# A change to a kernel

A Trainium2 kernel in Tile. Each change is traced through the code before it is run; then its result is given, and at the end why.

## The kernel

This version passes the check below. Parts that the changes do not touch are left out, as marked.

~~~python
import math
from contextlib import ExitStack
import concourse.bass as bass
import concourse.tile as tile
from concourse import mybir
from concourse.masks import make_identity
from concourse._compat import with_exitstack
F32 = mybir.dt.float32
BF16 = mybir.dt.bfloat16
I32 = mybir.dt.int32
AF = mybir.ActivationFunctionType
ALU = mybir.AluOpType
AX = mybir.AxisListType
PSUM = bass.MemoryType.PSUM
DRAM = bass.MemoryType.DRAM
P = 128
D = 256
EPS = 1e-5
JH = 13
J0 = 4
JC = 9
WC = 512
DI = 512
NG = DI // P
DS = 16
DTR = 16
DA = 64
BIG = 40.0
TOP_P = 0.9
NEG = -1e30
SEG = 128
RP0, RPT = 6, 6
UNDER = 24.0
HUGE = 1e38
J3 = 5
DL = 3
KC = 416
@with_exitstack
def gnn_kernel(ctx: ExitStack, tc: tile.TileContext, n: int, a: dict, out: bass.AP):
    nc = tc.nc
    nt = -(-n // P)
    npad = nt * P
    consts = ctx.enter_context(tc.tile_pool(name="consts", bufs=1))
    keep = ctx.enter_context(tc.tile_pool(name="keep", bufs=1))
    small = ctx.enter_context(tc.tile_pool(name="small", bufs=4))
    ident = consts.tile([P, P], F32, name="ident")
    make_identity(nc, ident)
    eps_t = consts.tile([P, 1], F32, name="eps_t")
    nc.vector.memset(eps_t, EPS)
    rdeg = consts.tile([P, nt], F32, name="rdeg")
    X = keep.tile([P, nt, D], F32, name="X")
    F = keep.tile([P, nt, D + 1], F32, name="F")
    col = keep.tile([P, nt, 2], F32, name="col")
    def load(pool, name):
        t = pool.tile(list(a[name].shape), F32, name=name)
        nc.sync.dma_start(t, a[name])
        return t
    def load_row(pool, name):
        src = a[name]
        t = pool.tile([P, D], F32, name=name)
        nc.sync.dma_start(t, bass.AP(tensor=src.tensor, offset=src.offset, ap=[[0, P], [1, D]]))
        return t
    def rstd_of(dst, var):
        std = small.tile([P, var.shape[1]], F32, name="std")
        nc.scalar.activation(std, var, AF.Sqrt, bias=eps_t)
        nc.vector.reciprocal(dst, std)
    def stats(mv, y):
        st = small.tile([P, 6], F32, name="bnst")
        nc.vector.bn_stats(st, y)
        nc.vector.bn_aggr(mv, st)
    def standardize(dst, y, mean, rstd):
        nc.vector.tensor_scalar(dst, y, mean, rstd, op0=ALU.subtract, op1=ALU.mult)
    def layernorm(dst, y):
        mv = small.tile([P, 2], F32, name="mv")
        stats(mv, y)
        rs = small.tile([P, 1], F32, name="rs")
        rstd_of(rs, mv[:, 1:2])
        standardize(dst, y, mv[:, 0:1], rs)
    def transposed(pool, psum, src, name):
        pt = psum.tile([P, D // P, P], F32, name="ps")
        for k in range(D // P):
            nc.tensor.transpose(pt[:, k, :], src[:, k * P:(k + 1) * P], ident)
        t = pool.tile([P, D // P, P], F32, name=name)
        nc.scalar.copy(t, pt)
        return t
    def aggregate(atp, psum, it, rhs, cols, jh=JH, source=None):
        acc = psum.tile([P, cols], F32, name="acc")
        for j0 in range(0, nt, jh):
            m = min(jh, nt - j0)
            if source is not None:
                nc.sync.dma_start(rhs[:, j0:j0 + m, :D], source[:, j0:j0 + m, :])
            at = atp.tile([P, jh, P], F32, name="at")
            nc.sync.dma_start(at[:, :m, :], a["adjT"][it][:, j0:j0 + m, :])
            for j in range(m):
                nc.tensor.matmul(acc, at[:, j, :], rhs[:, j0 + j, :],
                                 start=(j0 + j == 0), stop=(j0 + j == nt - 1))
        return acc
    def attend(pool, psum, w, rhs):
        acc = psum.tile([P, D], F32, name="acc")
        for j0 in range(0, nt, 4):
            m = min(4, nt - j0)
            pt = psum.tile([P, 4, P], F32, name="ps")
            for j in range(m):
                nc.tensor.transpose(pt[:, j, :], w[:, (j0 + j) * P:(j0 + j + 1) * P], ident)
            wt = pool.tile([P, 4, P], F32, name="wt", bufs=3)
# ... lines 106 to 110 left out
    wkq = [keep.tile([P, 2, 2 * DA], F32, name=f"wkq{h}") for h in range(2)]
    def projections(wpool, psum):
# ... lines 113 to 116 left out
        for k in range(2):
            pt = psum.tile([DA, P], F32, name="ps")
            nc.tensor.transpose(pt, w1[:, k, :], ident)
            wt = wpool.tile([DA, P], F32, name=f"w1t{k}")
            nc.scalar.copy(wt, pt)
            pw = psum.tile([P, DA], F32, name="ps")
            nc.tensor.matmul(pw, wt, w2, start=True, stop=True)
            for h in range(2):
                nc.scalar.copy(wkq[h][:, k, (1 - h) * DA:(2 - h) * DA], pw)
    with tc.tile_pool(name="l1b", bufs=1) as wpool, tc.tile_pool(name="l1at", bufs=2) as l1at:
        X0 = F[:, :, :D]
        with tc.tile_pool(name="l0", bufs=1) as pool, tc.tile_pool(name="l0w", bufs=2) as work, \
                tc.tile_pool(name="l0at", bufs=4) as atp, \
                tc.tile_pool(name="l0p", bufs=2, space=PSUM) as psum:
            xa = pool.tile([P, nt, D + 1], F32, name="xa")
            nc.vector.memset(xa[:, :, D:], 1.0)
            for it in range(nt):
                if it:
                    acc = aggregate(atp, psum, it, xa, D + 1)
                else:
                    acc = aggregate(atp, psum, it, xa, D + 1, J0, a["x"])
                    w0 = load(pool, "w0")
                xt = work.tile([P, D // P, P], F32, name="xt")
                nc.sync.dma_start(xt, a["xT"][:, :, it * P:(it + 1) * P])
                deg = small.tile([P, 1], F32, name="deg")
                nc.vector.tensor_scalar_add(deg, acc[:, D:D + 1], 1.0)
                nc.vector.reciprocal(rdeg[:, it:it + 1], deg)
                m = work.tile([P, D], F32, name="m")
                nc.vector.tensor_scalar_mul(m, acc[:, :D], rdeg[:, it:it + 1])
                mt = transposed(work, psum, m, "mt")
                po = psum.tile([P, D], F32, name="po")
# ... lines 148 to 150 left out
                y = work.tile([P, D], F32, name="y")
# ... lines 152 to 155 left out
        with tc.tile_pool(name="l1aw", bufs=1) as cwork, tc.tile_pool(name="l1c", bufs=2) as ch, \
                tc.tile_pool(name="l1t", bufs=3) as tmp, tc.tile_pool(name="l1s", bufs=2) as work, \
                tc.tile_pool(name="l1y", bufs=1, space=PSUM) as ypsum, \
                tc.tile_pool(name="l1p", bufs=2, space=PSUM) as psum, \
                tc.tile_pool(name="l1q", bufs=1, space=PSUM) as cpsum:
            def scratch():
                return tmp.tile([P, NG, 3 + WC], F32, name="t")
            gw = load(wpool, "gcn_w")
            w_dt = wpool.tile([6 * DS + DTR, DI], F32, name="w_dt")
# ... lines 165 to 167 left out
            def by_channel(name):
                t = wpool.tile([P, D // P], F32, name=name)
                nc.sync.dma_start(t, bass.AP(tensor=a[name].tensor, offset=a[name].offset, ap=[[1, P], [P, D // P]]))
                return t
# ... lines 172 to 176 left out
            carry = wpool.tile([P, DS, NG], F32, name="carry")
            nc.vector.memset(carry, 0.0)
            last = wpool.tile([P, NG, 3], F32, name="last")
            nc.vector.memset(last, 0.0)
            BC = 2 * DS
            w_sp = wpool.tile([P, NG, 3 * BC + DTR], F32, name="w_sp")
            nc.sync.dma_start(w_dt[3 * BC:, :], a["w_dt"])
            three = wpool.tile([3 * BC, BC], BF16, name="three")
# ... lines 185 to 188 left out
            wg = wpool.tile([P, 2, D + 2], F32, name="wg")
# ... lines 190 to 197 left out
            mhalf = wpool.tile([P, 4], F32, name="mhalf")
            nc.vector.memset(mhalf, -0.5)
            ends = []
            while not ends or ends[-1] < npad:
                prev = ends[-1] if ends else 0
                ends.append(min(npad, prev + min(WC, (len(ends) + 1) * P)))
            nch = len(ends)
            starts = [0] + ends[:-1]
            hTs, us, szs, splits = {}, {}, {}, {}
            def power(rs, var):
                nc.gpsimd.tensor_scalar(rs, var, EPS, None, op0=ALU.add)
                nc.gpsimd.tensor_tensor(rs, rs, mhalf[:, :var.shape[1]], op=ALU.pow)
            def convolve():
                rest = []
                full = 0
                for it in range(nt):
                    cb = cpsum.tile([P, 2, D], F32, name="cb")
                    acc, tp = cb[:, 0, :], cb[:, 1, :]
                    for j in range(nt):
                        if j % JC == 0:
                            m = min(JC, nt - j)
                            at = l1at.tile([P, JC, P], F32, name="at")
# ... lines 220 to 225 left out
                    m = cwork.tile([P, D], F32, name="m")
# ... lines 227 to 233 left out
                    mt = cwork.tile([P, D], F32, name="m")
                    nc.scalar.copy(mt, tp)
                    for k in range(2):
                        nc.tensor.matmul(acc, mt[:, k * P:(k + 1) * P], gw[:, k, :], start=(k == 0), stop=False)
                    nc.tensor.matmul(acc, one, gb, start=False, stop=True)
                    h = cwork.tile([P, D], F32, name="hn")
                    nc.scalar.activation(h, acc, AF.Relu)
                    rs = small.tile([P, 1], F32, name="rs")
                    nb = small.tile([P, 1], F32, name="nb")
                    def measure(h=h, rs=rs, nb=nb):
                        mv = small.tile([P, 2], F32, name="mv")
                        stats(mv, h)
                        power(rs, mv[:, 1:2])
                        nc.gpsimd.tensor_scalar(nb, mv[:, 0:1], rs, -1.0, op0=ALU.mult, op1=ALU.mult)
                    def norm(h=h, rs=rs, nb=nb):
                        tc.keep_in_program_order(nc.scalar.activation(h, h, AF.Identity, scale=rs, bias=nb))
                    def turn(it=it, h=h):
                        c = next(x for x in range(nch) if it * P < ends[x])
                        i = it * P - starts[c]
                        if i == 0:
                            hTs[c] = ch.tile([P, D // P, WC], F32, name="hT")
                        pt = psum.tile([P, WC], F32, name="ps")
                        for k in range(2):
                            nc.tensor.transpose(pt[:, k * P:(k + 1) * P], h[:, k * P:(k + 1) * P], ident)
                        for k in range(2):
                            nc.scalar.activation(hTs[c][:, k, i:i + P], pt[:, k * P:(k + 1) * P], AF.Identity,
                                                 scale=g1[:, k:k + 1], bias=b1[:, k:k + 1])
# ... lines 261 to 272 left out
            def pump(steps=1, tiles=0):
                nonlocal done
                while steps > 0 or done < min(tiles, nt):
                    t = next(stream, None)
                    if t is None:
                        return values()
                    done, steps = t, steps - 1
            def values():
# ... lines 281 to 285 left out
                pt = psum.tile([P, WC], F32, name="ps")
                for k in range(2):
                    nc.tensor.transpose(pt[:, k * P:(k + 1) * P], X[:, it, k * P:(k + 1) * P], ident)
                xt = cwork.tile([P, D], F32, name="m")
                nc.scalar.copy(xt, pt[:, :D])
                po = psum.tile([P, WC], F32, name="ps")
# ... lines 292 to 297 left out
            def project(c, g, w):
                ps = psum.tile([P, WC], F32, name="ps")
                for k in range(2):
                    nc.tensor.matmul(ps[:, :w], w_in[:, k, g * P:(g + 1) * P], hTs[c][:, k, :w],
                                     start=(k == 0), stop=(k == 1))
                return ps[:, :w]
            def head(c):
                w = ends[c] - starts[c]
                xc = scratch()
                nc.gpsimd.tensor_copy(xc[:, :, :3], last)
                u = us[c] = ch.tile([P, NG, WC], F32, name="u", bufs=1)[:, :, :w]
                for g in range(NG + 1):
# ... lines 310 to 318 left out
                    if g < NG:
                        yield None
                nc.gpsimd.tensor_copy(last, xc[:, :, w:w + 3])
                yield None
                nc.scalar.activation(u, u, AF.Silu)
                ps = psum.tile([P, WC], F32, name="ps")
# ... lines 325 to 327 left out
                parts = splits[c] = ch.tile([3 * BC, WC], BF16, name="parts")[:, :w]
# ... lines 329 to 337 left out
                for g in range(NG):
                    ps = psum.tile([P, WC], F32, name="ps")
                    nc.tensor.matmul(ps[:, :w], w_dt[3 * BC:, g * P:(g + 1) * P], left[3 * BC:],
                                     start=True, stop=True)
                    nc.scalar.activation(v[:, g, :], ps[:, :w], AF.Identity, bias=b_dt[:, g:g + 1])
                    nc.scalar.activation(e[:, g, :], ps[:, :w], AF.Abs, bias=b_dt[:, g:g + 1])
# ... lines 344 to 354 left out
                dt = ch.tile([P, NG, WC], F32, name="dt", bufs=1)[:, :, :w]
                nc.vector.scalar_tensor_tensor(dt, v, 0.0, e1, op0=ALU.max, op1=ALU.add)
                du = ch.tile([P, NG, WC], F32, name="du", bufs=1)[:, :, :w]
# ... lines 358 to 361 left out
            def gate_input(c, g):
                w = us[c].shape[2]
                if g == 0:
                    szs[c] = ch.tile([P, NG, WC], F32, name="sz", bufs=1)[:, :, :w]
                nc.scalar.copy(szs[c][:, g, :], project(c, NG + g, w))
            dAs, dbs = ([cwork.tile([P, NG * (1 + WC)], F32, name=f"{x}{i}") for i in range(2)] for x in ("dA", "db"))
            def by_group(t, w):
                return t[:, :NG * (1 + w)].rearrange("p (g w) -> p g w", g=NG)
            def row(c, s):
                parts = splits[c]
                w = parts.shape[1]
                pb = psum.tile([P, WC], F32, name="ps")[:, :w]
                with tc.high_priority():
                    nc.tensor.matmul(pb, three[:, s:s + 1].to_broadcast([3 * BC, P]), parts, start=True, stop=True)
                B = work.tile([P, 1, WC], F32, name="row", bufs=2)[:, :, :w]
                with tc.high_priority():
                    nc.scalar.copy(B[:, 0, :], pb)
                return B
            def decay(x, s):
                c, dt, du = x
                w = dt.shape[2]
                dA, db = (by_group(x[s % 2], w) for x in (dAs, dbs))
                if s < 2 and (c == 0 or w != ends[c - 1] - starts[c - 1]):
                    nc.gpsimd.memset(dA[:, :, 0:1], 0.0)
                nc.gpsimd.tensor_copy(db[:, :, 0], carry[:, s, :])
                for g in range(NG):
                    nc.scalar.activation(dA[:, g, 1:], dt[:, g, :], AF.Exp, scale=A[:, g, s:s + 1])
            def feed(x, s, B):
                du = x[2]
                w = du.shape[2]
                nc.vector.tensor_mul(by_group(dbs[s % 2], w)[:, :, 1:], du, B.to_broadcast([P, NG, w]))
            def scan(x, s):
                w = x[2].shape[2]
                h = work.tile([P, NG * (1 + WC)], F32, name="h")
                m = NG * (1 + w)
                nc.vector.tensor_tensor_scan(h[:, :m], dAs[s % 2][:, :m], dbs[s % 2][:, :m],
                                             initial=0.0, op0=ALU.mult, op1=ALU.add)
                h = by_group(h, w)
                nc.gpsimd.tensor_copy(carry[:, s, :], h[:, :, w])
                return h[:, :, 1:]
            def reader(x, s):
                parts = splits[x[0]]
                w = parts.shape[1]
                C = cpsum.tile([P, 1, WC], F32, name="C")[:, :, :w]
                nc.tensor.matmul(C[:, 0, :], three[:, DS + s:DS + s + 1].to_broadcast([3 * BC, P]), parts,
                                 start=True, stop=True)
                return C
            def gate(c, ys):
                sz = szs[c]
                for g in range(NG):
                    nc.vector.tensor_mul(sz[:, g, :], ys[g][:, :sz.shape[2]], sz[:, g, :])
            def back(c):
                sz = szs[c]
                m = sz.shape[2] // P
                mv = small.tile([P, WC // P, 2], F32, name="mvc")
                for i in range(m):
                    it = starts[c] // P + i
                    po = psum.tile([P, WC], F32, name="ps")[:, :D]
# ... lines 420 to 422 left out
                    nc.vector.tensor_add(X[:, it, :], X0[:, it, :], po)
                    stats(mv[:, i, :], X[:, it, :])
                rs = small.tile([P, WC // P], F32, name="rsc")
                power(rs[:, :m], mv[:, :m, 1])
                nb = small.tile([P, WC // P], F32, name="nbc")
                nc.gpsimd.tensor_tensor(nb[:, :m], mv[:, :m, 0], rs[:, :m], op=ALU.mult)
                nc.gpsimd.tensor_scalar(nb[:, :m], nb[:, :m], -1.0, None, op0=ALU.mult)
                yield
                for i in range(m):
                    it = starts[c] // P + i
                    x = nc.scalar.activation(X[:, it, :], X[:, it, :], AF.Identity, scale=rs[:, i:i + 1], bias=nb[:, i:i + 1])
                    if i == 0:
                        tc.keep_in_program_order(x)
# ... lines 436 to 447 left out
            C = reader(x, 0)
            ys = ahead = None
            for c in range(nch):
                w = us[c].shape[2]
                for s in range(DS):
# ... lines 453 to 467 left out
                    if nxt:
                        C = reader(*nxt)
                    if s == 0:
                        ys = [ypsum.tile([P, WC], F32, name=f"y{g}") for g in range(NG)]
                        for g in range(NG):
                            nc.tensor.matmul(ys[g][:, :w], ident, us[c][:, g, :], start=True, stop=False)
                    for g in range(NG):
                        nc.tensor.matmul(ys[g][:, :w], ident, h[:, g, :], start=False, stop=(s == DS - 1))
                    if s == 0 and c:
                        tail = back(c - 1)
                    if s in (0, 4) and c:
                        next(tail)
                    if 2 <= s < 2 + NG:
                        gate_input(c, s - 2)
                    if s == 8:
                        nc.scalar.activation(szs[c], szs[c], AF.Silu)
                    if c or s % 4 < 3:
                        pump()
                    if DS - 13 <= s < DS - 1 and c + 1 < nch:
                        if s == DS - 13:
                            pump(steps=0, tiles=ends[c + 1] // P)
                            ahead = head(c + 1)
                        y = next(ahead)
                if c + 1 < nch:
                    x = y
# ... lines 493 to 495 left out
            while valued < nt:
                values()
    half = nt // 2 * P
    nseg = npad // SEG
    with tc.tile_pool(name="l3", bufs=1) as pool, tc.tile_pool(name="l3d", bufs=1, space=DRAM) as dram:
        kT = [pool.tile([2 * DA, half], F32, name=f"kT{p}") for p in range(2)]
        qd = [dram.tile([nt, 2 * DA, P], F32, name=f"qd{p}") for p in range(2)]
        mhalf = pool.tile([P, 1], F32, name="mhalf")
        nc.vector.memset(mhalf, -0.5)
        def power(rs, mv):
            nc.gpsimd.tensor_scalar(rs, mv[:, 1:2], EPS, None, op0=ALU.add)
            nc.gpsimd.tensor_tensor(rs, rs, mhalf, op=ALU.pow)
        def key_and_query(work, ps, p, it, xt):
            h, j = divmod(it * P, half)
            for k in range(2):
                nc.tensor.matmul(ps, wkq[h][:, k, :], xt[:, k, :], start=(k == 0), stop=(k == 1))
            key, query = (slice(x * DA, (x + 1) * DA) for x in (h, 1 - h))
            nc.scalar.copy(kT[p][key, j:j + P], ps[key, :])
            q = work.tile([2 * DA, P], F32, name="q")
            nc.scalar.copy(q[query, :], ps[query, :])
            for x in (0, DA):
                nc.sync.dma_start(qd[p][it, x:x + DA, :], q[query, :])
        def layer2_any():
            with tc.tile_pool(name="l2", bufs=1) as pool, tc.tile_pool(name="l2w", bufs=2) as work, \
                    tc.tile_pool(name="l2p", bufs=3, space=PSUM) as psum:
                wg = load(pool, "gat_w")
                asr, ads = (load_row(pool, x) for x in ("attn_src", "attn_dst"))
                H = F[:, :, :D]
                src = pool.tile([P, npad], F32, name="src")
                mv_all = pool.tile([P, nt, 2], F32, name="mv_all")
                rs_all = pool.tile([P, nt], F32, name="rs_all")
                for it in range(nt):
                    xt = transposed(work, psum, X[:, it, :], "xt")
                    po = psum.tile([P, D], F32, name="acc")
# ... lines 530 to 532 left out
                    for k, v in enumerate((asr, ads)):
                        scr = work.tile([P, D], F32, name="scr")
                        nc.vector.scalar_tensor_tensor(scr, H[:, it, :], 1.0, v, op0=ALU.mult, op1=ALU.mult,
                                                       accum_out=col[:, it, k:k + 1])
                for j0 in range(0, nt, 4):
                    m = min(4, nt - j0)
                    pt = psum.tile([P, 4, P], F32, name="ps")
# ... lines 540 to 542 left out
                for it in range(nt):
                    ad = work.tile([P, n], F32, name="ad", bufs=1)
                    nc.sync.dma_start(ad, a["adj"][it * P:(it + 1) * P, :])
                    s = work.tile([P, npad], F32, name="s")
                    if npad > n:
                        nc.vector.memset(s[:, n:], 0.0)
                    sn = s[:, :n]
# ... lines 550 to 552 left out
                    neg = small.tile([P, 1], F32, name="neg")
# ... lines 554 to 556 left out
                    den = small.tile([P, 1], F32, name="den")
# ... lines 558 to 561 left out
                    o = work.tile([P, D], F32, name="o")
                    nc.vector.tensor_scalar_mul(o, acc, den)
                    ex = work.tile([P, D], F32, name="ex")
# ... lines 565 to 572 left out
                for it in range(nt):
                    xt = transposed(work, psum, X[:, it, :], "xt")
                    key_and_query(work, psum.tile([P, P], F32, name="ps"), 0, it, xt)
        with tc.tile_pool(name="l2c", bufs=1) as cpool:
            fit = cpool.tile([1, 1], I32, name="fit")
            with tc.tile_pool(name="l2a", bufs=1) as wpool, \
                    tc.tile_pool(name="l2p", bufs=3, space=PSUM) as psum:
                big = wpool.tile([P, nt, 2], F32, name="big")
                nc.scalar.activation(big, col, AF.Abs)
                m = wpool.tile([P, 2], F32, name="m")
                nc.vector.reduce_max(m, big.rearrange("p t k -> p k t"), axis=AX.X)
                pm = psum.tile([2, P], F32, name="ps")
                nc.tensor.transpose(pm, m, ident)
                m2 = wpool.tile([2, 1], F32, name="m2")
                nc.vector.reduce_max(m2, pm, axis=AX.X)
                one = wpool.tile([2, 1], F32, name="one")
                nc.vector.memset(one, 1.0)
                ps = psum.tile([1, 1], F32, name="ps")
                nc.tensor.matmul(ps, m2, one, start=True, stop=True)
                f = wpool.tile([1, 1], F32, name="f")
                nc.vector.tensor_scalar(f, ps, BIG, None, op0=ALU.is_le)
                nc.vector.tensor_copy(fit, f)
                q = cpool.tile([P, nt], F32, name="q")
                nc.scalar.activation(q, col[:, :, 0], AF.Exp, scale=0.8)
                eps = cpool.tile([P, nt], F32, name="eps")
                nc.scalar.activation(eps, col[:, :, 1], AF.Exp, scale=-1.0)
                nc.vector.tensor_scalar_mul(eps, eps, 1e-8)
                r = cpool.tile([P, npad], F32, name="r")
                for j0 in range(0, nt, 4):
                    m = min(4, nt - j0)
                    pt = psum.tile([P, 4, P], F32, name="ps")
# ... lines 604 to 607 left out
            def layer2():
                with tc.tile_pool(name="l2", bufs=1) as pool, tc.tile_pool(name="l2w", bufs=2) as work, \
                        tc.tile_pool(name="l2at", bufs=5) as atp, \
                        tc.tile_pool(name="l2p", bufs=3, space=PSUM) as psum:
                    def project(it):
                        xt = transposed(work, psum, X[:, it, :], "xt")
                        key_and_query(work, psum.tile([P, P], F32, name="ps"), 0, it, xt)
                    for it in range(nt):
                        acc = psum.tile([P, D + 1], F32, name="acc")
                        for j0 in range(0, nt, JH):
                            m = min(JH, nt - j0)
                            at = atp.tile([P, JH, P], F32, name="at")
                            nc.sync.dma_start(at[:, :m, :], a["adjT"][it][:, j0:j0 + m, :])
                            w = work.tile([P, JH, P], F32, name="w", bufs=1)
# ... lines 622 to 631 left out
                        den = small.tile([P, 1], F32, name="den")
                        nc.vector.tensor_add(den, acc[:, D:], eps[:, it:it + 1])
                        nc.vector.reciprocal(den, den)
                        ex = work.tile([P, D], F32, name="ex")
                        nc.vector.tensor_scalar(ex, acc[:, :D], den, 0.0, op0=ALU.mult, op1=ALU.min)
                        nc.scalar.activation(ex, ex, AF.Exp)
                        o = work.tile([P, D], F32, name="o")
# ... lines 639 to 641 left out
                        mv = small.tile([P, 2], F32, name="mv")
                        stats(mv, o)
                        rs = small.tile([P, 1], F32, name="rs")
                        power(rs, mv)
                        nc.gpsimd.tensor_scalar(X[:, it, :], o, mv[:, 0:1], rs, op0=ALU.subtract, op1=ALU.mult)
                    project(nt - 1)
            with tc.If(nc.values_load(fit[0:1, 0:1]) > 0) as small_scores:
# ... lines 649 to 651 left out
        sd = dram.tile([nt, P, D], F32, name="sd")
        u1, u2 = (load(pool, x) for x in ("U1", "U2"))
        g3, b3 = (load_row(pool, x) for x in ("ln3_g", "ln3_b"))
        ones = pool.tile([P, 8 * max(RP0, RPT)], F32, name="ones")
        nc.vector.memset(ones, 1.0)
        count = pool.tile([P, 8], F32, name="count")
        for k in range(8):
            nc.vector.memset(count[:, k:k + 1], k)
        valid = pool.tile([P, 1], F32, name="valid")
        if npad > n:
            nc.vector.reduce_sum(valid, ident[:, P - (npad - n):], axis=AX.X)
            nc.vector.tensor_scalar(valid, valid, -1.0, 1.0, op0=ALU.mult, op1=ALU.add)
        else:
            nc.vector.memset(valid, 1.0)
        Y = F[:, :, :D]
        G = pool.tile([P, nt, D], F32, name="G")
        tots, vs, kepts = ([pool.tile([P, nt], F32, name=f"{x}{p}") for p in range(2)] for x in ("tot", "v", "kept"))
        def in_order(op):
            return lambda *x, **k: tc.keep_in_program_order(op(*x, **k))
        def scores(work, psum, p, q, e):
            copy = in_order(nc.scalar.copy) if p else nc.scalar.copy
            if npad > n:
                nc.gpsimd.memset(e[:, n:], NEG)
            halves = e.rearrange("p (h c) -> p h c", h=2)
            for c0 in range(0, half, KC):
                pl = psum.tile([P, 2, 512], F32, name="sc", bufs=1)
                ws = [min(KC, n - c0 - h * half) for h in range(2)]
                with tc.high_priority():
                    for h, w in enumerate(ws):
                        k = slice(h * DA, (h + 1) * DA)
                        nc.tensor.matmul(pl[:, h, :w], q[k, :], kT[p][k, c0:c0 + w], start=True, stop=True)
                if ws[0] == ws[1]:
                    copy(halves[:, :, c0:c0 + ws[0]], pl[:, :, :ws[0]])
# ... lines 685 to 688 left out
        def aggregated(atp, psum, it, rhs, each=J3):
            acc = psum.tile([P, D], F32, name="acc")
            for j0 in range(0, nt, J3):
                m = min(J3, nt - j0)
                at = atp.tile([P, J3, P], F32, name="at")
                nc.sync.dma_start(at[:, :m, :], a["adjT"][it][:, j0:j0 + m, :])
                for j in range(m):
                    nc.tensor.matmul(acc, at[:, j, :], rhs[:, j0 + j, :],
                                     start=(j0 + j == 0), stop=(j0 + j == nt - 1))
                    if (j0 + j) % each == each - 1 or j0 + j == nt - 1:
                        yield None
            yield acc
        def diffused(work, atp, psum, p, it, out, each=J3):
            rd = rdeg[:, it:it + 1]
            t = work.tile([P, D], F32, name="t")
            nc.gpsimd.tensor_scalar(t, (Y if p else X)[:, it, :], rd, None, op0=ALU.mult)
            if p:
                s = work.tile([P, D], F32, name="s")
                nc.sync.dma_start(s, sd[it])
                nc.gpsimd.tensor_tensor(t, t, s, op=ALU.add)
            for acc in aggregated(atp, psum, it, Y if p else X, each):
                if acc is None:
                    yield
            d = work.tile([P, D], F32, name="xf", bufs=DL + 2)
            nc.vector.scalar_tensor_tensor(d, acc, rd, t, op0=ALU.mult, op1=ALU.add)
            out.append(d)
        def attended(work, psum, e, rhs, tp=2, copy=nc.scalar.copy):
            acc = psum.tile([P, D], F32, name="acc")
            for j0 in range(0, nt, 4):
                m = min(4, nt - j0)
                pt = psum.tile([P, 4, P], F32, name="tp", bufs=tp)
                for j in range(m):
                    nc.tensor.transpose(pt[:, j, :], e[:, (j0 + j) * P:(j0 + j + 1) * P], ident)
                wt = work.tile([P, 4, P], F32, name="wt", bufs=3)
# ... lines 723 to 728 left out
        def last_of(steps):
            *_, x = steps
            return x
        def segment_tops(cand, z, m=nseg):
            for s in range(m):
                nc.vector.max(cand[:, s * 8:(s + 1) * 8], z[:, s * SEG:(s + 1) * SEG])
        def candidates(work):
            return work.tile([P, nseg * 8], F32, name="cand")
        def ranked(work, cand, rounds):
            top = work.tile([P, 8 * rounds], F32, name="top")
            rest = work.tile([P, nseg * 8], F32, name="rest", bufs=1)
            for r in range(rounds):
                left = rest if r else cand
                nc.vector.max(top[:, r * 8:(r + 1) * 8], left)
                if r + 1 < rounds:
                    nc.vector.match_replace(rest, top[:, r * 8:(r + 1) * 8], left, NEG)
            return top
        def crossing(work, v, top, base, lim):
            k = top.shape[1]
            cs = work.tile([P, k], F32, name="cs", bufs=1)
            nc.vector.tensor_tensor_scan(cs, ones[:, :k], top, initial=base, op0=ALU.mult, op1=ALU.add)
            over = work.tile([P, k], F32, name="over", bufs=1)
            nc.vector.scalar_tensor_tensor(over, cs, lim, top, op0=ALU.is_ge, op1=ALU.mult)
            nc.vector.reduce_max(v, over, axis=AX.X)
            return cs
        def t1(sm, name, w=1):
            return sm.tile([P, w], F32, name=name)
        def limit(sm, total):
            lim = t1(sm, "lim")
            nc.vector.tensor_scalar_mul(lim, total, TOP_P)
            return lim
        def search_short(work, sm, e, total, v, kept):
            cand = candidates(work)
            segment_tops(cand, e)
            top = ranked(work, cand, RP0)
            neg = t1(sm, "neg")
            nc.vector.tensor_scalar_mul(neg, top[:, 0:1], -1.0)
            nc.scalar.activation(e, e, AF.Exp, bias=neg, accum_out=total)
            nc.scalar.activation(top, top, AF.Exp, bias=neg)
            crossing(work, v, top, 0.0, limit(sm, total))
            nc.vector.scalar_tensor_tensor(e, e, v, e, op0=ALU.is_ge, op1=ALU.mult, accum_out=kept)
            yield
        here = tc.keep_in_program_order
        bound = [None]
        def search_long(work, sm, e, total, v, kept, halves=False):
            def t(name):
                return t1(sm, name)
            m8, neg, hneg, root = t1(sm, "m8", 8), t("neg"), t("hneg"), t("root")
            nc.vector.max(m8, e[:, :KC])
            nc.vector.tensor_scalar_mul(hneg, m8[:, 0:1], -0.5)
            nc.vector.tensor_scalar_mul(neg, m8[:, 0:1], -1.0)
            junk = work.tile([P, npad], BF16, name="junk", bufs=1)
            yield
            here(nc.scalar.activation(junk, e, AF.Exp, bias=hneg, scale=0.5, accum_out=root))
            yield
            here(nc.scalar.activation(e, e, AF.Exp, bias=neg, accum_out=total))
            yield
            lim = limit(sm, total)
            c1 = t("c1")
            nc.vector.reciprocal(c1, root)
            nc.vector.tensor_mul(c1, c1, total)
            nc.vector.scalar_tensor_tensor(c1, c1, 0.301, c1, op0=ALU.mult, op1=ALU.mult)
            nc1, f1, sg, k1, m1 = t("nc1"), t("fs1"), t("sg"), t("k1"), t("m1")
            nc.vector.tensor_scalar_mul(nc1, c1, -1.0)
            yield
            here(nc.scalar.activation(junk, e, AF.Relu, bias=nc1, accum_out=f1))
            yield
            here(nc.scalar.activation(junk, e, AF.Sign, bias=c1, scale=-1.0, accum_out=sg))
            yield
            nc.vector.tensor_scalar(k1, sg, -0.5, npad / 2, op0=ALU.mult, op1=ALU.add)
            nc.vector.scalar_tensor_tensor(m1, k1, c1, f1, op0=ALU.mult, op1=ALU.add)
            rc, na = t("rc"), t("na")
            nc.vector.reciprocal(rc, c1)
            nc.vector.tensor_scalar(na, m1, lim, rc, op0=ALU.subtract, op1=ALU.mult)
            den, nu, p, q = t("den"), t("nu"), t("p"), t("q")
            nc.vector.tensor_scalar(den, k1, 0.5, UNDER, op0=ALU.mult, op1=ALU.add)
# ... lines 805 to 822 left out
            yield
            here(nc.scalar.activation(junk, e, AF.Relu, bias=nc2, accum_out=f2))
            yield
            here(nc.scalar.activation(junk, e, AF.Sign, bias=c2, scale=-1.0, accum_out=sg))
            yield
            nc.vector.tensor_scalar(k2, sg, -0.5, npad / 2, op0=ALU.mult, op1=ALU.add)
            nc.vector.scalar_tensor_tensor(m2, k2, c2, f2, op0=ALU.mult, op1=ALU.add)
            nc.vector.tensor_sub(dm, m1, m2)
# ... lines 831 to 839 left out
            for h, r in enumerate((rest, base)):
                part = e[:, h * half:(h + 1) * half]
                z = work.tile([P, half], F32, name="z", bufs=1)
# ... lines 843 to 876 left out
        def normalizer(sm, kept, total):
            f = t1(sm, "f")
            nc.vector.scalar_tensor_tensor(f, total, 1e-12, kept, op0=ALU.mult, op1=ALU.max)
            nc.vector.reciprocal(f, f)
            return f
        def first(work, psum, it, acc, f, xf):
            xa = work.tile([P, D], F32, name="h")
            nc.scalar.mul(xa, acc, f)
            yield
            pt = psum.tile([P, 4, P], F32, name="pj")
# ... lines 887 to 889 left out
            xt = work.tile([P, 4, P], F32, name="xt", bufs=1)
            nc.vector.tensor_copy(xt, pt)
            yield
            ps = psum.tile([P, 2, D], F32, name="pj")
            pg = psum.tile([P, 2, D], F32, name="pj")
# ... lines 895 to 903 left out
            s = work.tile([P, D], F32, name="s")
            nc.vector.tensor_add(s, ps[:, 0, :], X[:, it, :])
            nc.sync.dma_start(sd[it], s)
            nc.scalar.copy(Y[:, it, :], ps[:, 1, :])
            nc.scalar.copy(G[:, it, :], pg[:, 0, :])
            key_and_query(work, pg[:, 1, :P], 1, it, xt[:, 2:, :])
            yield
        def second(work, psum, it, acc, f, xf):
            h = work.tile([P, D], F32, name="h")
            nc.vector.scalar_tensor_tensor(h, acc, f, xf, op0=ALU.mult, op1=ALU.add)
            xb = work.tile([P, D], F32, name="t")
            nc.gpsimd.tensor_tensor(xb, X[:, it, :], b3, op=ALU.add)
            mv = small.tile([P, 2], F32, name="mv")
            stats(mv, h)
            rs = small.tile([P, 1], F32, name="rs")
            power(rs, mv)
            yield
            nc.vector.scalar_tensor_tensor(h, h, mv[:, 0:1], g3, op0=ALU.subtract, op1=ALU.mult)
            nc.vector.scalar_tensor_tensor(h, h, rs, xb, op0=ALU.mult, op1=ALU.add)
            mv = small.tile([P, 2], F32, name="mv")
            stats(mv, h)
            rs = small.tile([P, 1], F32, name="rs")
            power(rs, mv)
            yield
            nb = small.tile([P, 1], F32, name="nb")
            nc.vector.scalar_tensor_tensor(nb, mv[:, 0:1], -1.0, rs, op0=ALU.mult, op1=ALU.mult)
            here(nc.scalar.activation(h, h, AF.Identity, scale=rs, bias=nb))
            m = min(P, n - it * P)
            nc.sync.dma_start(out[it * P:it * P + m, :], h[:m, :])
            yield
        def unresolved(sm, psum, p):
            tol = 4e-6
            tot, v, kept = tots[p], vs[p], kepts[p]
            a, f1, f2 = (sm.tile([P, nt], F32, name=x, bufs=1) for x in ("fa", "f1", "f2"))
            nc.vector.scalar_tensor_tensor(a, tot, -TOP_P, kept, op0=ALU.mult, op1=ALU.add)
            nc.vector.scalar_tensor_tensor(f1, tot, tol, a, op0=ALU.mult, op1=ALU.add)
            nc.vector.tensor_scalar(f1, f1, 0.0, None, op0=ALU.is_ge)
            nc.vector.tensor_sub(a, a, v)
            nc.vector.scalar_tensor_tensor(f2, tot, -tol, a, op0=ALU.mult, op1=ALU.add)
            nc.vector.scalar_tensor_tensor(f1, f2, 0.0, f1, op0=ALU.is_lt, op1=ALU.mult)
            nc.vector.tensor_scalar(f1, f1, -1.0, 1.0, op0=ALU.mult, op1=ALU.add)
            nc.vector.tensor_mul(f1[:, nt - 1:], f1[:, nt - 1:], valid)
            pf = psum.tile([1, nt], F32, name="acc")
            nc.tensor.matmul(pf, ones[:, 0:1], f1, start=True, stop=True)
            fl = pool.tile([1, nt + 1], F32, name=f"fl{p}")
            nc.vector.tensor_copy(fl[:, :nt], pf)
            nc.vector.reduce_sum(fl[:, nt:], pf, axis=AX.X)
            return fl
        def both(*parts):
            parts = list(parts)
            while parts:
                parts = [x for x in parts if next(x, parts) is not parts]
        with tc.tile_pool(name="l3w", bufs=2) as work, tc.tile_pool(name="l3s", bufs=4) as sm, \
                tc.tile_pool(name="l3at", bufs=3) as atp:
            def start(p, t, es, searches, search):
                q = work.tile([2 * DA, P], F32, name="q")
                nc.sync.dma_start(q, qd[p][t])
                es[t] = work.tile([P, npad], F32, name="e", bufs=4)
                searches[t] = search(work, sm, es[t], *(x[p][:, t:t + 1] for x in (tots, vs, kepts)),
                                     **({"halves": True} if p and t == nt - 1 else {}))
                return scores(work, psum, p, q, es[t])
            with tc.tile_pool(name="l3p", bufs=2, space=PSUM) as psum:
                es, searches, xfs, todo = {}, {}, [], None
                for i in range(-1, nt):
                    parts = []
                    if i + 1 < nt:
                        parts.append(start(0, i + 1, es, searches, search_short))
                    more = range(len(xfs), min(nt, i + DL + 1))
                    for j in more[:1]:
                        parts.append(diffused(work, atp, psum, 0, j, xfs))
                    both(*parts)
                    if todo is not None:
                        next(todo)
                    if i + 1 < nt:
                        next(searches[i + 1])
                    for j in more[1:]:
                        both(diffused(work, atp, psum, 0, j, xfs))
                    if i >= 0:
                        f = normalizer(sm, kepts[0][:, i:i + 1], tots[0][:, i:i + 1])
                        values = attended(work, psum, es[i], X)
                        next(values)
                        if todo is not None:
                            next(todo)
                        todo = first(work, psum, i, last_of(values), f, xfs[i])
                        next(todo)
                both(todo)
                fl0 = unresolved(sm, psum, 0)
            with tc.tile_pool(name="l3q", bufs=3, space=PSUM) as psum:
                es, searches, xfs = {}, {}, []
                result = iter(())
                for i in range(-2, nt + 1):
                    def search(t):
                        if 0 <= t < nt:
                            next(searches[t])
                    values, logits, spread = iter(()), iter(()), iter(())
                    if 0 < i:
                        values = attended(work, psum, es[i - 1], G, 3, in_order(nc.scalar.copy))
                    if i + 2 < nt:
                        logits = start(1, i + 2, es, searches, search_long)
                    more = range(len(xfs), min(nt, max(i, 0) + DL + 1))
                    if more:
                        spread = diffused(work, atp, psum, 1, more[0], xfs, 5)
                    search(i)
                    next(spread, None)
                    next(values, None)
                    search(i + 1)
                    next(result, None)
                    search(i)
                    search(i)
                    next(spread, None)
                    next(values, None)
                    search(i + 1)
                    next(result, None)
                    search(i + 1)
                    search(i)
                    next(spread, None)
                    next(values, None)
                    search(i + 1)
                    next(spread, None)
                    next(values, None)
                    search(i + 1)
                    for _ in result:
                        pass
                    search(i)
                    next(logits, None)
                    next(spread, None)
                    next(values, None)
                    next(logits, None)
                    search(i + 1)
                    search(i)
                    next(values, None)
                    search(i + 1)
                    next(logits, None)
                    both(spread)
                    next(values, None)
                    search(i + 1)
                    both(logits)
                    search(i)
                    search(i + 2)
                    if 0 < i:
                        f = normalizer(sm, kepts[1][:, i - 1:i], tots[1][:, i - 1:i])
                        result = second(work, psum, i - 1, next(values), f, xfs[i - 1])
                    for j in more[1:]:
                        both(diffused(work, atp, psum, 1, j, xfs))
                both(result)
                fl = unresolved(sm, psum, 1)
            fi0 = pool.tile([1, nt + 1], I32, name="fi0")
            fi1 = pool.tile([1, nt + 1], I32, name="fi1")
            nc.vector.tensor_copy(fi0, fl0)
            nc.vector.tensor_scalar_add(fl, fl, fl0[:, nt:])
            nc.vector.tensor_copy(fi1, fl)
        def top_p(work, sm, pw, e, total):
            lim = limit(sm, total)
            junk = work.tile([P, n], BF16, name="junk", bufs=1)
            c, d, mass = (t1(sm, x) for x in ("c", "d", "mass"))
            nc.vector.memset(c, 2.0 ** -7)
            def over():
                nc.vector.scalar_tensor_tensor(junk, e, c, e, op0=ALU.is_ge, op1=ALU.mult, accum_out=mass)
            for step in (8, 4, 2, 1):
                over()
                hi, lo = (2.0 ** (step // 2), 2.0 ** -(step // 2)) if step > 1 else (1.0, 0.5)
                nc.vector.tensor_scalar(d, mass, lim, hi - lo, op0=ALU.is_ge, op1=ALU.mult)
                nc.vector.scalar_tensor_tensor(c, d, lo, c, op0=ALU.add, op1=ALU.mult)
# ... lines 1067 to 1069 left out
            for k in range(23):
                over()
                nc.vector.tensor_scalar(d, mass, lim, 0.5 if k < 22 else 1.0, op0=ALU.is_ge, op1=ALU.subtract)
                nc.vector.scalar_tensor_tensor(c, d, bits[:, k:k + 1], c, op0=ALU.mult, op1=ALU.add)
            nc.vector.scalar_tensor_tensor(junk, e, c, e, op0=ALU.is_gt, op1=ALU.mult, accum_out=mass)
            ties = t1(sm, "ties")
            nc.vector.reciprocal(ties, c)
            nc.vector.tensor_sub(d, lim, mass)
            nc.vector.tensor_scalar(ties, ties, d, 1.0, op0=ALU.mult, op1=ALU.add)
            nc.vector.tensor_scalar(junk, e, c, None, op0=ALU.is_equal)
            r = work.tile([P, n], F32, name="rank", bufs=1)
            nc.vector.tensor_tensor_scan(r, junk, junk, initial=0.0, op0=ALU.add, op1=ALU.max)
            nc.vector.scalar_tensor_tensor(r, r, ties, junk, op0=ALU.is_lt, op1=ALU.mult)
            nc.vector.scalar_tensor_tensor(r, e, c, r, op0=ALU.is_gt, op1=ALU.max)
            kept = t1(sm, "kept")
            nc.vector.scalar_tensor_tensor(e, e, 1.0, r, op0=ALU.mult, op1=ALU.mult, accum_out=kept)
            return kept
        def again(p, it):
            with tc.tile_pool(name="l3w", bufs=2) as work, tc.tile_pool(name="l3s", bufs=1) as sm, \
                    tc.tile_pool(name="l3at", bufs=2) as atp, tc.tile_pool(name="l3p", bufs=2, space=PSUM) as psum:
# ... lines 1090 to 1092 left out
                q = work.tile([2 * DA, P], F32, name="q")
                nc.sync.dma_start(q, qd[p][it])
                e = work.tile([P, npad], F32, name="e", bufs=1)
                both(scores(work, psum, p, q, e))
                m8, neg, total = t1(sm, "m8", 8), t1(sm, "neg"), t1(sm, "total")
                nc.vector.max(m8, e)
                nc.vector.tensor_scalar(neg, m8[:, 0:1], -1.0, math.log(1.5), op0=ALU.mult, op1=ALU.add)
                nc.scalar.activation(e, e, AF.Exp, bias=neg, accum_out=total)
                f = normalizer(sm, top_p(work, sm, pw, e[:, :n], total), total)
                xfs = []
                both(diffused(work, atp, psum, p, it, xfs))
                acc = last_of(attended(work, psum, e, G if p else X))
                both((second if p else first)(work, psum, it, acc, f, xfs[0]))
        bad = nc.values_load(fi1[0:1, nt:nt + 1])
        with tc.If(bad > 0):
# ... lines 1108 to 1112 left out
def kernel(**inputs):
# ... lines 1114 to 1118 left out
    nt = -(-n // P)
    npad = nt * P
    def rows(w):
        return w.reshape(w.shape[0] // P, P, *w.shape[1:]).swapaxes(0, 1)
    x = np.pad(i["x"], ((0, npad - n), (0, 0)))
    adj = np.pad(i["adj"], ((0, npad - n), (0, npad - n)))
    u = {k: np.stack([rows(m.T) for m in i[f"L3_gnn_{k}"]], 1) for k in ("U1", "U2")}
    arrays = {
# ... lines 1127 to 1155 left out
    arrays = {k: np.ascontiguousarray(v) for k, v in arrays.items()}
    nc = bacc.Bacc("TRN2", target_bir_lowering=False, num_devices=1)
    aps = {
        k: nc.dram_tensor(f"in_{k}", v.shape, mybir.dt.from_np(v.dtype), kind="ExternalInput").ap()
        for k, v in arrays.items()
    }
    out = nc.dram_tensor("out", (n, D), F32, kind="ExternalOutput").ap()
# ... lines 1163 to 1167 left out
~~~

## The check

Each version is built for the chip and then run in the instruction-level simulator with its race detector on. The run must end, and the outputs must be finite and agree with the reference within bounds. A version can fail by a data race, a semaphore race, a deadlock, NaN or inf, wrong values, a read of memory that it has not written, or a refusal by the build. The simulator fills memory that was never written with NaN and refuses most reads of bytes that still belong to an earlier tile. Tile gives a tile its slot at its first write; tiles of one tag take their slots in the order in which the code first writes them, while other ready work may be reordered; a deadlock over slots is found when the kernel is built.

## Change 1, to the kernel above

~~~diff
--- before.py
+++ after.py
@@ -926,7 +926,7 @@
             power(rs, mv)
             yield
             nb = small.tile([P, 1], F32, name="nb")
-            nc.vector.scalar_tensor_tensor(nb, mv[:, 0:1], -1.0, rs, op0=ALU.mult, op1=ALU.mult)
+            nc.gpsimd.tensor_scalar(nb, mv[:, 0:1], rs, -1.0, op0=ALU.mult, op1=ALU.mult)
             here(nc.scalar.activation(h, h, AF.Identity, scale=rs, bias=nb))
             m = min(P, n - it * P)
             nc.sync.dma_start(out[it * P:it * P + m, :], h[:m, :])
@@ -1002,44 +1002,40 @@
                         logits = start(1, i + 2, es, searches, search_long)
                     more = range(len(xfs), min(nt, max(i, 0) + DL + 1))
                     if more:
-                        spread = diffused(work, atp, psum, 1, more[0], xfs, 5)
+                        spread = diffused(work, atp, psum, 1, more[0], xfs, 1)
+                    def slot(products, looks, pair=False):
+                        if pair:
+                            next(logits, None)
+                        for _ in range(products):
+                            next(spread, None)
+                        next(values, None)
+                        search(looks)
                     search(i)
-                    next(spread, None)
-                    next(values, None)
-                    search(i + 1)
+                    slot(3, i + 1, True)
                     next(result, None)
                     search(i)
-                    search(i)
-                    next(spread, None)
-                    next(values, None)
-                    search(i + 1)
-                    next(result, None)
                     search(i + 1)
                     search(i)
-                    next(spread, None)
+                    next(logits, None)
+                    next(result, None)
+                    search(i + 2)
+                    for _ in range(3):
+                        next(spread, None)
                     next(values, None)
-                    search(i + 1)
-                    next(spread, None)
-                    next(values, None)
-                    search(i + 1)
+                    search(i)
                     for _ in result:
                         pass
+                    slot(3, i + 1, True)
+                    slot(3, i + 1, True)
+                    both(logits)
                     search(i)
-                    next(logits, None)
-                    next(spread, None)
-                    next(values, None)
-                    next(logits, None)
+                    slot(5, i + 2)
                     search(i + 1)
                     search(i)
-                    next(values, None)
-                    search(i + 1)
-                    next(logits, None)
+                    slot(5, i + 1)
+                    slot(4, i + 1)
                     both(spread)
-                    next(values, None)
-                    search(i + 1)
-                    both(logits)
                     search(i)
-                    search(i + 2)
                     if 0 < i:
                         f = normalizer(sm, kepts[1][:, i - 1:i], tots[1][:, i - 1:i])
                         result = second(work, psum, i - 1, next(values), f, xfs[i - 1])
~~~

### Trace

1. Hunks in order.
 - In `second`, `nb` moves from VectorE to `nc.gpsimd.tensor_scalar(nb, mv[:, 0:1], rs, -1.0, ...)`. Its operands are `[P,1]` tiles in SBUF.
 - `diffused(..., 5)` becomes `diffused(..., 1)`. This changes only how often the aggregation into PSUM tag `acc` yields.
 - A closure `slot` steps `logits`, `spread`, `values` and one search.
 - The schedule of `search`, `logits`, `result`, `spread` and `values` is rewritten. It touches tags `e`, `sc`, `tp`, `acc`, `at`, `xf`, and the tiles inside `search_long`, among them `junk` with `bufs=1`.

2. Is the new `nb` legal and equal? It computes mean·rs·(−1), the same product as before. `measure` already writes `nc.gpsimd.tensor_scalar(nb, mv[:, 0:1], rs, -1.0, ...)` in this form. `mv` and `rs` are `small` tiles in SBUF, so the Trainium skill's bar on GpSimd touching PSUM does not apply. It closes.

3. Do the `spread` steps add up? The shapes fit nt = 26, since half = 13·128 = 1664 = 4·416. `aggregated` with each = 1 yields None 26 times (at j0+j = 25 both conditions hold, with one yield), then `acc`. The calls are 3+3+3+3+5+5+4 = 26. The line `both(spread)` then runs the `xf` write and the append. If nt differed, `next(spread, None)` and `both(spread)` would still drain it. Counts close.

4. `values`: 26 tiles in blocks of four make seven blocks. The calls are one in the first slot, one in the middle, two in the next two slots, then three in the last slots: 7. The old code also made 7. The closing `next(values)` is therefore at the same position, although the yields of `attended` are partly left out. `result` still gets two `next` calls and one drain.

5. The `acc` slots: the previous result's `acc`, the aggregation's and the attention's are alive together, against `bufs=3`. The first slot writes the aggregation's first and then the attention's, as before, and `next(result)` then reads the oldest. The order is unchanged and no fourth is asked for before that read.

6. Is `e` read before it is written? Step 1 of a search reads `e[:, :KC]`. It is now run by `search(i + 2)`, after two `next(logits)` calls. Chunk c0 = 0 covers those columns; the yields of `scores` are partly left out, but two steps precede. Step 2 reads all of `e` and comes after `both(logits)`. For `e` with `bufs=4`, the live tiles are i−1, i, i+1 and i+2; tile i−2 was finished by the prior iteration's `values`. No failure is seen here.

7. Totals per search.
 - Old: one call as i+2, eight as i+1, seven as i, together 16.
 - New: two as i+2 (`search(i + 2)` and `slot(5, i + 2)`), seven as i+1, seven as i, together 16.
 - No StopIteration arises from the total.

8. What does each step of `search_long` touch?
 - Step 1: m8, hneg, neg, and the call `junk = work.tile([P, npad], BF16, name="junk", bufs=1)`.
 - Step 2: `here(nc.scalar.activation(junk, e, AF.Exp, bias=hneg, scale=0.5, accum_out=root))`, the first write of `junk`, where it takes its slot.
 - Step 3: Exp into `e`. Step 4: c1 and nc1.
 - Step 5: Relu into `junk`. Step 6: Sign into `junk`.
 - Step 7: k1 and onward; lines 805 to 822 are left out, ending at a printed `yield`.
 - Step 8 at the earliest: `here(nc.scalar.activation(junk, e, AF.Relu, bias=nc2, accum_out=f2))`.
 - Step 9 at the earliest: the Sign with c2 into `junk`.

 Unseen yields could only push the last two later.

9. With one slot, `junk` of search t must not be first written before search t−1 has made its last `junk` write. Old schedule: step 2 of t came at the first `search(i + 1)` with t = i+1. By then t−1 = i had made 1+8 steps plus the opening `search(i)`, so 10. Step 9 was past, and the old order fits.

10. New schedule: step 2 of t comes at `slot(5, i + 2)` with t = i+2. How far is t−1 = i+1? It made two steps in the previous iteration. In this one it gets the first slot (3), the bare `search(i + 1)` (4), and the two `slot(3, i + 1, True)` calls (5, 6). So it stands at step 6. Steps 7, 8 and 9 follow through `search(i + 1)`, `slot(5, i + 1)` and `slot(4, i + 1)`.

11. First trips.
 - i = −2: `search(0)` runs steps 1 and 2, and `junk` of tile 0 takes the only slot.
 - i = −1: tile 0 reaches step 6, then `slot(5, 1)` runs step 2 of tile 1, the Exp into `junk` of tile 1. It needs the slot, whose release depends on every access of tile 0's `junk`, steps 8 and 9 included.

 A middle trip (i = 10) repeats this with tiles 11 and 12. At the last trips, i+2 ≥ nt makes `search` do nothing, but the conflict came long before.

12. Could the scheduler run tile 0's Relu and Sign first? All of these go through `here = tc.keep_in_program_order`, so the Exp of tile 1 precedes tile 0's Relu with nc2 among the kept ScalarE instructions. Reordering is shut off by `here(...)`. Tile 1's Exp waits for the release, the release waits for tile 0's Relu and Sign, and those wait behind tile 1's Exp. This is a cycle over one slot.

13. Could a left-out line break the cycle? The printed Relu and Sign still name `junk`; only an unseen reassignment of it in lines 805 to 822 could help, and nothing printed suggests one. Tags such as `m8` and `hneg` sit in `sm` with four slots. `z` and `rest` (`bufs=1`) belong to later steps, and the preceding search has finished by the time those run.

14. Weighing: the operand change, the step counts and the reads of `e` show no fault. The `junk` cycle is met first, at i = −1, on every schedule, because both the slot order and the ScalarE order are fixed. The forecast is a deadlock over slots, found when the kernel is built.

Verdict before the run: it deadlocks (chance of passing: 4 in 100).

### Result

The version deadlocked.

~~~text
DeadlockException: Deadlock detected!
Tile e_19223 (needed by I-19239, InstMemset from kernel.py::674) is waiting for a slot of tag 'e' (without tag= or offset=, a tile's tag is its name) of pool 'l3w' (bufs=4); all of that tag's slots are held by e_18478, e_18692, e_18774, e_18937.
Tile q_19221 (needed by I-19222, InstDMACopy from kernel.py::960) is waiting for a slot of tag 'q' (without tag= or offset=, a tile's tag is its name) of pool 'l3w' (bufs=2); all of that tag's slots are held by q_18772, q_18935.
Tile sc_18823 (needed by I-18824, InstMatmult from kernel.py::682) is waiting for a slot of tag 'sc' (without tag= or offset=, a tile's tag is its name) of pool 'l3q' (bufs=1); all of that tag's slots are held by sc_18791.
Tile junk_18722 (needed by I-18734, InstActivation from kernel.py::782) is waiting for a slot of tag 'junk' (without tag= or offset=, a tile's tag is its name) of pool 'l3w' (bufs=1); all of that tag's slots are held by junk_18506.
Tile s_20176 (needed by I-20177, InstDMACopy from kernel.py::707) is waiting for a slot of tag 's' (without tag= or offset=, a tile's tag is its name) of pool 'l3w' (bufs=2); all of that tag's slots are held by s_19556, s_19866.
Tile t_19554 (needed by I-19555, InstTensorScalarPtr from kernel.py::704) is waiting for a slot of tag 't' (without tag= or offset=, a tile's tag is its name) of pool 'l3w' (bufs=2); all of that tag's slots are held by t_19244, t_19270.
Tile at_19425 (needed by I-19426, InstDMACopy from kernel.py::694) is waiting for a slot of tag 'at' (without tag= or offset=, a tile's tag is its name) of pool 'l3at' (bufs=3); all of that tag's slots are held by at_19250, at_19329, at_19385.
If the tiles on a line above must be live at the same time, raise bufs= for their tag or give some of them another tag.
  line 1159, in kernel: with tile.TileContext(nc) as tc:
~~~

## Trying a fix

Step 10 found it, and steps 11 and 12 close the cycle: junk_18722, needed by the Exp at line 782, waits for the one slot held by junk_18506. `slot(5, i + 2)` sets it off; that call must go to tile i+1, keeping 16 steps per search.

~~~diff
--- before.py
+++ after.py
@@ -1030,5 +1030,5 @@
                     both(logits)
                     search(i)
-                    slot(5, i + 2)
+                    slot(5, i + 1)
                     search(i + 1)
                     search(i)
~~~

Step 2 of tile i+1 now follows step 10 of tile i, as in the passing kernel, so all printed writes of `junk` likely precede the next tile's Exp. The calls are 1, 8 and 7, again 16, and no tile is added to SBUF. The early step 1 still rests on two `logits` steps covering the first `KC` columns, and left-out yields could hide another order fault; both risks look small. Chance of passing: 88 in 100.

The patched version passed the check.

The pass confirms that moving one call frees the `junk` slot in time and that 16 steps still complete each search; the patched version was not run on a chip. It cures the fault and gives up one part of the change: the first Exp of tile i+2 no longer starts a trip early. "that call must go to tile i+1" is too strong: `bufs=2` for `junk` would also remove the one-slot wait, if the space allows. The forecast's "likely" rests on left-out lines.

## Why change 1 failed

A tile keeps its slot until its last access, and where all of an engine's instructions are kept in program order, as ScalarE's are in this loop, none can pass one that waits in front of it. The first half comes from how Tile gives out slots, the second from `here = tc.keep_in_program_order`. Before the change, search t first wrote `junk` when search t−1 had made 10 steps, past its last printed use, so one slot was enough.

On a chip. The build stops while the instructions are being ordered, so no program exists and nothing reaches a chip.

The trace in hindsight. The forecast was right, and by the real cause. Steps 8 to 12 decided it, and they hold. Recounted, the 16 search calls in each order, the 26 `spread` steps and the 7 `values` calls hold too.

Step 3 rests on nt = 26, inferred from `half` and `KC`, since the shape is not printed. Steps 4, 6, 8 and 13 lean on left-out lines of `attended`, `scores` and `search_long`. The result settles step 13's doubt: no unseen line frees the slot. It does not settle the Pool `nb` or the early first read of `e`, because that version was not run; the patched version keeps both and passed the check, though neither was tested alone.

To carry over. When a change reorders the steps of generators that share a tag with `bufs=N`, count how far the generators whose tiles hold the tag's slots have come when a later one first writes that tag; here N is 1. If each of those tiles has a remaining access pinned behind the new tile's first write, here by `keep_in_program_order`, no slot of the tag can ever be released.
